# A change to a kernel

A Trainium2 kernel in raw Bass. Each change is traced through the code before it is run; then its result is given, and at the end why.

## The inputs

The reference program's inputs, by name, type and shape:

~~~text
L0_attn_x: float32 [1, 2048, 128]
L0_attn_ln_g: float32 [128]
L0_attn_ln_b: float32 [128]
L0_attn_w1_w: float32 [128, 128]
L0_attn_w1_b: float32 [128]
L0_attn_v1_w: float32 [128, 128]
L0_attn_v1_b: float32 [128]
L0_attn_w2_w: float32 [128, 128]
L0_attn_w2_b: float32 [128]
L0_attn_conv_w: float32 [128, 1, 3]
L0_attn_A_log: float32 [128, 16]
L0_attn_D_skip: float32 [128]
L0_attn_W_dt: float32 [128, 128]
L0_attn_b_dt: float32 [128]
L0_attn_W_B: float32 [128, 16]
L0_attn_W_C: float32 [128, 16]
L0_ffn_Wr: float32 [128, 8]
L0_ffn_br: float32 [8]
L0_ffn_W1: float32 [8, 128, 512]
L0_ffn_b1: float32 [8, 512]
L0_ffn_W2: float32 [8, 512, 128]
L0_ffn_b2: float32 [8, 128]
L0_c: float32 [1, 128]
L0_wmod: float32 [128, 768]
L1_attn_Wq: float32 [128, 128]
L1_attn_bq: float32 [128]
L1_attn_Wk: float32 [128, 128]
L1_attn_bk: float32 [128]
L1_attn_Wv: float32 [128, 128]
L1_attn_bv: float32 [128]
L1_attn_Wo: float32 [128, 128]
L1_attn_bo: float32 [128]
L1_ffn_router_w: float32 [8, 128]
L1_ffn_w1: float32 [8, 128, 512]
L1_ffn_w2: float32 [8, 512, 128]
L1_c: float32 [1, 128]
L1_wmod: float32 [128, 768]
~~~

## The kernel

This version passes the check below. Parts that the changes do not touch are left out, as marked.

~~~python
from contextlib import ExitStack
import numpy as np
import concourse.bass as bass
from concourse import mybir
F32 = mybir.dt.float32
BF16 = mybir.dt.bfloat16
ALU = mybir.AluOpType
ACT = mybir.ActivationFunctionType
AX = mybir.AxisListType
D = 128
L = 2048
C = 512
NC = L // C
TILES = L // 128
TPC = C // 128
HALF = L // 2
NS = 16
EPS = 1e-5
COLS = ["ln_g", "ln_b", "w1_b", "v1_b", "w2_b", "b_dt", "D_skip", "conv0", "conv1", "conv2",
        "c0", "c1", "bq", "bk", "bo", "part1", "part2"]
COL = {n: i for i, n in enumerate(COLS)}
A_LOG = len(COLS)
NCOLS = A_LOG + NS
MATS = ["w1", "v1", "w2", "W_dt", "W_BC", "WqT", "WkT", "WvT", "WoT", "ident", "mean", "group", "rotate", "bv_rows"]
MAT = {n: i for i, n in enumerate(MATS)}
SA, CA, GA, SB, CB, GB = range(6)
NE = 8
HC = 4
CAP = 308
REP = 128 // NE
ROUNDS = 8
I32 = mybir.dt.int32
NH = 16
HD = D // NH
UN = 4
KT = TILES
SCALE = float(HD) ** -0.5
THETA = 10000.0
SHIFT = 2
GROUP = 3 * HD
VM = 32
STACK_LOADS = 13
def maxima_stream():
    found = []
    for step in range(KT):
        found += [(step, "scores", (step, c)) for c in range(NC)]
        if step and step % 4 == 0:
            found.append((step, "row", step // 4 - 1))
    found.append((KT - 1, "row", 3))
    return found
STREAM = maxima_stream()
SN = len(STREAM)
RING = 3
assert SN % RING == 2
def build(nc, xT_in, cols_in, mats_in, wmod_in, bcsel_in, router_in, digits_in, cos_in, sin_in, zero_in, moe_in, out):
    with ExitStack() as ctx:
        def sb(name, shape, dt=F32):
            return ctx.enter_context(nc.sbuf_tensor(name, shape, dt))
        def phase():
            inner = ExitStack()
            return inner, lambda name, shape, dt=F32: inner.enter_context(nc.sbuf_tensor(name, shape, dt))
        def sem(name):
            return ctx.enter_context(nc.semaphore(name))
        psum = ctx.enter_context(nc.psum_tensor("psum", [128, 8, C], F32))
        def banks(b, n):
            return psum[:, b:b + n, :].rearrange("p b c -> p (b c)")
        cols = sb("cols", [128, NCOLS])
# ... lines 68 to 86 left out
        def col(name):
            return cols[:, COL[name]:COL[name] + 1]
        def mat(name):
            return mats[:, MAT[name], :]
        def modc(layer, j):
            return mod[:, 6 * layer + j:6 * layer + j + 1]
# ... lines 93 to 109 left out
        gates_dram = [nc.dram_tensor(f"gates_dram{n}", (NE, L), F32).ap() for n in range(2)]
        ident_b = sb("ident_b", [128, 128], BF16)
        tile_max = sb("tile_max", [128, KT, NC])
# ... lines 113 to 162 left out
        q_stack = attn_sb("q_stack", [128, UN, L], BF16)
# ... lines 164 to 168 left out
        parts_dram = [nc.dram_tensor(n, (128, 3, L), BF16).ap() for n in ("q_dram", "k_dram")]
        o_dram = nc.dram_tensor("o_dram", (128, NC, C), F32).ap()
        sums_dram = nc.dram_tensor("sums_dram", (NH, NC, C), F32).ap()
        inv_dram = nc.dram_tensor("inv_dram", (NH, L), F32).ap()
# ... lines 173 to 227 left out
        yv_ready = sem("yv_ready")
        w2_ps = sem("w2_ps")
        w2_o_ready = sem("w2_o_ready")
        thr_count_done = sem("thr_count_done")
        qk_ps, qk_raw, rot_ps = sem("qk_ps"), sem("qk_raw"), sem("rot_ps")
        tables_in = sem("tables_in")
        cos_ready, sin_ready, roped = sem("cos_ready"), sem("sin_ready"), sem("roped")
        hi_ready, rest_ready, mid_ready, lo_ready = (sem(n) for n in ("hi_ready", "rest_ready", "mid_ready", "lo_ready"))
        parts_stored = sem("parts_stored")
        stack_step, stacks_clear = sem("stack_step"), sem("stacks_clear")
        stack_in = [sem(f"stack_in{u}") for u in range(UN)]
        av_ps, v_pad, v_all_ready, v_head_ready = sem("av_ps"), sem("v_pad"), sem("v_all_ready"), sem("v_head_ready")
        s1_ps, s1_read, max_step, max_parts_ready = (sem(n) for n in ("s1_ps", "s1_read", "max_step", "max_parts_ready"))
        s2_ps, p_ready, pv_done, o_copied = (sem(n) for n in ("s2_ps", "p_ready", "pv_done", "o_copied"))
        o_stored = [sem(f"o_stored{k}") for k in range(2)]
        o_in, sums_in, inv_ready, inv_stored, inv_in = (sem(n) for n in ("o_in", "sums_in", "inv_ready", "inv_stored", "inv_in"))
        attn_ready, wo_ps, wo_o_ready = sem("attn_ready"), sem("wo_ps"), sem("wo_o_ready")
        names = ["logits_ready", "route_step", "exp_ready", "wide_ready", "rep_ps", "rep_ready", "thr_step",
                 "thr_counted", "gates_final", "gates_stored", "hid_ps", "hid_ready", "out_ps", "out_gated", "acc_done"]
        ms = []
        for layer in range(2):
            m = {n: sem(f"l{layer}_{n}") for n in names}
            m["weights_in"] = [sem(f"l{layer}_weights_in{k}") for k in range(2)]
            m["gates_in"] = [sem(f"l{layer}_gates_in{k}") for k in range(2)]
            ms.append(m)
        block = ctx.enter_context(nc.Block())
        def chunk(t, c):
            return t[:, c * C:(c + 1) * C]
        def half(t, hf):
            return t[:, hf * HALF:(hf + 1) * HALF]
        @block.sync
        def _(sp):
# ... lines 260 to 266 left out
            def moe(layer):
                m = ms[layer]
                w1_in, w2_in = moe_in[layer][:2]
                def weights(e, k):
                    at = bass.ds(e, 1)
                    sp.dma_start(w1s[:, k, :], w1_in[at].rearrange("o p f -> (o p) f")).then_inc(m["weights_in"][k], 16)
                    sp.dma_start(w2s[:, k, :, :], w2_in[at].rearrange("o p c d -> (o p) c d")).then_inc(m["weights_in"][k], 16)
                    if layer == 0:
                        b1_in, b2_in = moe_in[layer][2:]
                        sp.dma_start(b1s[:, k, :], b1_in[at].rearrange("o p c -> (o p) c")).then_inc(m["weights_in"][k], 16)
                        sp.dma_start(b2s[:, k, :], b2_in[at].rearrange("o p c -> (o p) c")).then_inc(m["weights_in"][k], 16)
                def gates(e, k):
                    sp.dma_start(gate_bc[:, k, :], gates_dram[layer][bass.ds(e, 1)].rearrange("o t -> (o t)").partition_broadcast(128)).then_inc(m["gates_in"][k], 16)
                if layer:
                    sp.wait_ge(ms[0]["out_gated"], 2 + NE * NC)
                for k in range(2):
                    weights(k, k)
                sp.wait_ge(m["rep_ready"] if layer else m["gates_final"], 1)
                final = gates_rep if layer else gate_valid
                for e in range(NE):
# ... lines 287 to 295 left out
            def attention():
# ... lines 297 to 299 left out
                for hf in range(2):
                    sp.wait_ge(lo_ready, 4 * hf + 4)
                    sp.wait_ge(mid_ready, 4 * hf + 4)
                    for j in range(2):
                        at = slice(hf * HALF, (hf + 1) * HALF)
                        sp.dma_start(parts_dram[j][:, :, at], qk_parts[j][:, :, at]).then_inc(parts_stored, 16)
                sp.wait_ge(parts_stored, 64)
                sp.wait_ge(stacks_clear, 1)
                def stack(h, u):
                    rows = bass.ds(h * HD, HD)
                    q, k = q_stack[:, u, :], k_stack[:, u, :]
                    sp.dma_start(q[0:SHIFT].bitcast(F32), zero_in).then_inc(stack_in[u], 16)
                    for a in range(3):
                        lo = SHIFT + a * GROUP
                        sp.dma_start(q[lo:lo + GROUP], parts_dram[0][rows].rearrange("i b t -> (i b) t")).then_inc(stack_in[u], 16)
                        for b in range(3):
                            sp.dma_start(k[lo + b:lo + GROUP:3], parts_dram[1][rows, a, :]).then_inc(stack_in[u], 16)
                def store(h, u):
                    sp.wait_ge(o_copied, h + 2)
                    for j in range(NC):
                        sp.dma_start(o_dram[bass.ds(h * HD, HD), j, :], o_sb[32 * j:32 * j + HD, u % 2, :]).then_inc(o_stored[u % 2], 16)
                        sp.dma_start(sums_dram[bass.ds(h, 1), j, :], o_sb[32 * j + HD:32 * j + HD + 1, u % 2, :]).then_inc(o_stored[u % 2], 16)
                for u in range(UN):
                    stack(u, u)
                with sp.Fori(0, NH // UN - 1) as i:
                    for u in range(UN):
                        h = i * UN + u
                        store(h, u)
                        sp.wait_ge(s2_ps, h * 2 * KT + 2 * KT)
                        stack(h + UN, u)
                for u in range(UN):
                    store(NH - UN + u, u)
                for k in range(2):
                    sp.wait_ge(o_stored[k], 128 * (NH // 2 + 1))
                sp.dma_start(sums[:], sums_dram.rearrange("h j t -> (h j t)").rearrange("(p t) -> p t", p=128)).then_inc(sums_in, 16)
                sp.dma_start(attnT[:], o_dram.rearrange("r j t -> r (j t)")).then_inc(o_in, 16)
# ... lines 336 to 347 left out
        def _(pe):
            mm = nc.tensor.matmul
            def modulation():
                pe.wait_ge(wmod_loaded, 16)
                pe.wait_ge(silu_c_ready, 1)
                for j in range(12):
                    i = mm(psum[:, 7, j:j + 1], wmod[:, j, :], silu_c[:, j // 6:j // 6 + 1],
                           start=True, stop=True)
                i.then_inc(mod_ps_ready, 1)
            def layer_norm(k, src):
                def mean(c):
                    n = NC * k + c
                    if k == 0:
                        pe.wait_ge(x_in[c], 16)
                    else:
                        pe.wait_ge(ln_in_ready, NC * (k - 1) + c + 1)
                    if n >= 2:
                        pe.wait_ge(ln_xc_ready, n - 1)
                    mm(psum[:, c % 2, :], mat("mean"), chunk(src, c), start=True, stop=True).then_inc(ln_mean_ready, 1)
                def var(c):
                    n = NC * k + c
                    pe.wait_ge(ln_sq_ready, n + 1)
                    if n >= 2:
                        pe.wait_ge(ln_xn_ready, n - 1)
                    for t in range(TPC):
                        i = mm(psum[:, 2 + c % 2, t:t + 1], ln_sq[:, c % 2, t * 128:(t + 1) * 128], mat("mean")[:, 0:1],
                               start=True, stop=True)
                    i.then_inc(ln_var_ready, 1)
                def spread_rstd(c):
                    n = NC * k + c
                    pe.wait_ge(ln_rstd_ready, n + 1)
                    for t in range(TPC):
                        i = mm(psum[:, 2 + c % 2, t * 128:(t + 1) * 128],
                               ln_rstd[:, c % 2, t:t + 1].to_broadcast([128, 128]), mat("ident"), start=True, stop=True)
                    i.then_inc(ln_bc_ready, 1)
# ... lines 383 to 388 left out
            def ssm_inputs():
                for c in range(NC):
# ... lines 391 to 394 left out
                    if c >= 2:
                        pe.wait_ge(v_ready, c - 1)
                    mm(psum[:, 6 + c % 2, :], mat("v1"), chunk(normT, c), start=True, stop=True).then_inc(v_ps, 1)
                pe.wait_ge(x1_ready, NC)
                pe.wait_ge(v_ready, NC)
                pe.wait_ge(ln_xn_ready, 2 * NC)
                for c in range(NC):
                    pe.wait_ge(u_ready, c + 1)
                    mm(psum[:, c, :], mat("W_dt"), chunk(uT, c), start=True, stop=True).then_inc(dt_ps, 1)
                    mm(psum[:, 4 + c, :], mat("W_BC"), chunk(uT, c), start=True, stop=True).then_inc(bc_ps, 1)
            def ssm_scan():
                def spread(bank, hf, column, done):
                    for j in range(2):
                        at = hf * HALF + j * C
                        i = mm(psum[:, bank + j, :], bcsel[:, bass.ds(column, 1)].to_broadcast([128, 128]),
                               bc_parts[:, at:at + C], start=True, stop=True)
                    i.then_inc(done, 1)
                def spread_b(hf, n, column):
                    pe.wait_ge(b_bc_used, n + 1)
                    spread(0, hf, column, b_bc_ready)
                def spread_c(hf, n, column):
                    pe.wait_ge(g_ready, n + 1)
                    spread(2, hf, column + NS, c_bc_ready)
                def add_y(hf, n, slot, last):
                    pe.wait_ge(g_ready, n + 2)
                    for j in range(2):
                        i = mm(psum[:, 4 + 2 * hf + j, :], mat("ident"), ssm_g[:, slot, j * C:(j + 1) * C],
                               start=False, stop=last, skip_group_check=True)
                    i.then_inc(y_added, 1)
                def state(hf, i, k, last=False):
                    n = i * 2 + (hf * NS + k)
                    column = i * 2 + k
                    spread_c(hf, n, column)
                    if not last:
                        spread_b(hf, n + 1, column + 1)
                    elif hf == 0:
                        spread_b(1, n + 1, 0)
                    add_y(hf, n, k, last)
# ... lines 433 to 447 left out
            def ssm_out():
                for c in range(NC):
                    pe.wait_ge(yv_ready, c // 2 + 1)
                    if c == 0:
                        pe.wait_ge(g_ready, 2 * NS + 1)
                    mm(psum[:, c, :], mat("w2"), chunk(yvT, c), start=True, stop=True).then_inc(w2_ps, 1)
            def route(layer, done):
                m = ms[layer]
# ... lines 456 to 468 left out
                if layer == 0:
                    with pe.Fori(0, ROUNDS) as r:
                        pe.wait_ge(m["thr_step"], r * 6 + 3)
                        mm(psum[:, 5, 0:1], mat("group"), thr_f["keep"][:], start=True, stop=True).then_inc(m["thr_counted"], 1)
            def experts(layer):
                m = ms[layer]
                pe.wait_ge(m["rep_ready"], 1)
                pe.sem_inc(m["out_ps"], 2)
                def up(i, k, tb):
                    n = i * 2 * NC + (k * NC + tb)
                    if tb == 0:
                        pe.wait_ge(m["weights_in"][k], (i + 1) * (64 if layer == 0 else 32))
                    for hc in range(HC):
                        pe.wait_ge(m["hid_ready"], n * HC + (hc + 1))
                        mm(psum[:, hc, :], w1s[:, k, hc * 128:(hc + 1) * 128], chunk(normT, tb),
                           start=True, stop=True).then_inc(m["hid_ps"], 1)
                def down(i, k, tb):
                    n = i * 2 * NC + (k * NC + tb)
                    pe.wait_ge(m["hid_ready"], n * HC + 2 * HC)
                    pe.wait_ge(m["out_gated"], n + 1)
                    for hc in range(HC):
                        j = mm(psum[:, 4 + tb % 2, :], w2s[:, k, hc, :], hidden[:, tb % 2, hc, :],
                               start=hc == 0, stop=hc == HC - 1)
                    j.then_inc(m["out_ps"], 1)
                def pair(i, last=False):
                    for q in range(2 * NC):
                        if q + 1 < 2 * NC:
                            up(i, (q + 1) // NC, (q + 1) % NC)
                        elif not last:
                            up(i + 1, 0, 0)
                        down(i, q // NC, q % NC)
# ... lines 500 to 503 left out
            def attention_inputs():
                done = 2 * NC
                pe.wait_ge(ln_xn_ready, 4 * NC)
                def project(m):
                    c, j = m // 2, m % 2
                    pe.wait_ge(normed_ready, done + c + 1)
                    if m >= 2:
                        pe.wait_ge(qk_raw, m - 1)
                    mm(psum[:, 4 + j, :], mat(("WqT", "WkT")[j]), chunk(normT, c), start=True, stop=True).then_inc(qk_ps, 1)
                def rotate(m):
                    c, j = m // 2, m % 2
                    pe.wait_ge(qk_raw, m + 1)
                    if m >= 2:
                        pe.wait_ge(sin_ready, m - 1)
                    mm(psum[:, 6 + j, :], mat("rotate"), chunk(qkT[j], c), start=True, stop=True).then_inc(rot_ps, 1)
                project(0)
                for m in range(2 * NC):
                    if m + 1 < 2 * NC:
                        project(m + 1)
                    rotate(m)
                for t in range(TILES):
                    mm(psum[:, t // TPC, (t % TPC) * 128:(t % TPC + 1) * 128], normT[:, t * 128:(t + 1) * 128], mat("WvT"),
                       start=True, stop=True).then_inc(av_ps, 1)
            def attention():
                pe.wait_ge(v_all_ready, TILES)
                pe.wait_ge(sin_ready, 2 * NC)
                pe.sem_inc(pv_done, 4)
                def ring(hs, p):
                    before = p - 3 if p >= RING else (-2, -1, -3)[p]
                    pe.wait_ge(s1_read, hs * SN + (before + 1 + RING))
                    return psum[:, 4 + p % RING, :]
                def maxima(hs, u, p):
                    step, kind, x = STREAM[p]
                    if p == 0:
                        pe.wait_ge(stack_in[u], (hs // UN if isinstance(hs, int) else hs_turn[0]) * (16 * STACK_LOADS) + 16 * STACK_LOADS)
                    bank = ring(hs, p)
                    if kind == "scores":
                        qt, c = x
                        i = mm(bank, q_stack[:, u, qt * 128:(qt + 1) * 128], k_stack[:, u, c * C:(c + 1) * C], start=True, stop=True)
                    else:
                        pe.wait_ge(max_parts_ready, hs * 4 + (x + 1))
                        for j in range(4):
                            i = mm(bank[0:SHIFT, j * 128:(j + 1) * 128], max_parts[:, x, j, :], ident_b[:], start=True, stop=True)
                    i.then_inc(s1_ps, 1)
                hs_turn = [0]
                def scores(h, u, t):
                    if t == 0:
                        pe.wait_ge(s1_read, h * SN + (SN + RING))
                    pe.wait_ge(p_ready, h * 2 * KT + (t + 1))
                    kt, b = t // 2, t % 2
                    for j in range(2):
                        at = b * HALF + j * C
                        i = mm(psum[:, 2 * b + j, :], k_stack[:, u, kt * 128:(kt + 1) * 128], q_stack[:, u, at:at + C], start=True, stop=True)
                    i.then_inc(s2_ps, 1)
                def values(h, u, kt):
                    if kt == 0:
                        pe.wait_ge(v_head_ready, h + 1)
                        pe.wait_ge(o_copied, h + 1)
                    pe.wait_ge(p_ready, h * 2 * KT + (2 * kt + 4))
                    for j in range(NC):
                        i = mm(psum[32 * j:32 * j + VM, 7, :], v_head[:, u, kt, :], probs[:, kt % 4, j * C:(j + 1) * C],
                               start=kt == 0, stop=kt == KT - 1)
                    i.then_inc(pv_done, 1)
                def head(h, u, following=True):
                    for kt in range(KT):
                        mine = [p for p in range(SN) if STREAM[p][0] == kt] if following else []
                        first, late = mine[:2], mine[2:]
                        scores(h, u, 2 * kt)
                        for p in first[:1]:
                            maxima(h + 1, (u + 1) % UN, p)
                        scores(h, u, 2 * kt + 1)
                        for p in first[1:]:
                            maxima(h + 1, (u + 1) % UN, p)
                        if kt:
                            values(h, u, kt - 1)
                        for p in late:
                            maxima(h + 1, (u + 1) % UN, p)
                    values(h, u, KT - 1)
                for p in range(SN):
                    maxima(0, 0, p)
                with pe.Fori(0, NH // UN - 1) as i:
                    for u in range(UN):
                        hs_turn[0] = i + 1 if u == UN - 1 else i
                        head(i * UN + u, u)
                for u in range(UN):
                    head(NH - UN + u, u, following=u < UN - 1)
            def attention_out():
                for c in range(NC):
                    pe.wait_ge(attn_ready, c + 1)
                    if c == 0:
                        pe.wait_ge(p_ready, 2 + 2 * KT * NH)
                    mm(psum[:, c, :], mat("WoT"), chunk(attnT, c), start=True, stop=True).then_inc(wo_ps, 1)
            pe.wait_ge(params_in, 48)
            modulation()
            layer_norm(0, xT)
            layer_norm(1, h0T)
            ssm_inputs()
            ssm_scan()
# ... lines 602 to 613 left out
        def _(act):
            f = nc.scalar.activation
            def modulation():
                act.dma_start(wmod[:], wmod_in).then_inc(wmod_loaded, 16)
                act.wait_ge(params_in, 48)
                f(silu_c[:], cols[:, COL["c0"]:COL["c0"] + 2], ACT.Silu).then_inc(silu_c_ready, 1)
            def layer_norm(k):
                def square(c):
                    n = NC * k + c
                    act.wait_ge(ln_xc_ready, n + 1)
                    if n >= 2:
                        act.wait_ge(ln_var_ready, n - 1)
                    f(ln_sq[:, c % 2, :], chunk(ln_xc, c), ACT.Square).then_inc(ln_sq_ready, 1)
                def std(c):
                    n = NC * k + c
                    act.wait_ge(ln_var_ready, n + 1)
                    if n >= 2:
                        act.wait_ge(ln_rstd_ready, n - 1)
                    f(ln_std[:, c % 2, :], psum[:, 2 + c % 2, 0:TPC], ACT.Sqrt, bias=eps_col[:]).then_inc(ln_std_ready, 1)
# ... lines 633 to 637 left out
            def ssm_inputs():
# ... lines 639 to 648 left out
                for hf in range(2):
                    act.wait_ge(dt_ps, 2 * hf + 2)
                    f(half(dt_x, hf), banks(2 * hf, 2), ACT.Identity, bias=col("b_dt")).then_inc(dt_x_ready, 1)
                    act.wait_ge(dt_x_ready, hf + 1)
                    f(half(dt_abs, hf), half(dt_x, hf), ACT.Abs).then_inc(dt_abs_ready, 1)
                    act.wait_ge(bc_ps, 2 * hf + 2)
                    f(half(bc_p1, hf), banks(4 + 2 * hf, 2), ACT.Identity).then_inc(bc_p1_ready, 1)
                for hf in range(2):
                    act.wait_ge(dt_abs_ready, hf + 1)
                    f(half(dt_z, hf), half(dt_abs, hf), ACT.Exp, scale=-1.0).then_inc(dt_z_ready, 1)
                    act.wait_ge(bc_r1_ready, hf + 1)
                    f(half(bc_p2, hf), half(bc_r1, hf), ACT.Identity).then_inc(bc_p2_ready, 1)
                for hf in range(2):
                    act.wait_ge(dt_w_ready, hf + 1)
                    f(half(dt_ln, hf), half(dt_w, hf), ACT.Ln).then_inc(dt_ln_ready, 1)
            def ssm_scan():
                act.wait_ge(negA_ready, 1)
                for hf in range(2):
                    act.wait_ge(dt_ready, hf + 1)
                    with act.Fori(0, NS // 2) as i:
                        for k in range(2):
                            act.wait_ge(scan_done, i * 2 + (hf * NS + k + 1))
                            f(ssm_dA[:, k, :], half(dtT, hf), ACT.Exp,
                              scale=negA[:, bass.ds(i * 2 + k, 1)]).then_inc(dA_ready, 1)
            def ssm_out():
                act.wait_ge(mod_ready, 2)
                for c in range(NC):
                    act.wait_ge(w2_ps, c + 1)
                    if c >= 2:
                        act.wait_ge(ln_in_ready, NC + c - 1)
                    f(proj_o[:, c % 2, :], psum[:, c, :], ACT.Identity, bias=gated_w2b[:],
                      scale=modc(0, GA)).then_inc(w2_o_ready, 1)
            def route(layer):
                m = ms[layer]
                act.wait_ge(m["route_step"], 3)
                f(rt["prob"][:], rt["logit"][:], ACT.Exp).then_inc(m["exp_ready"], 1)
                act.wait_ge(m["rep_ps"], 1)
                f(gates_rep[:], banks(0, 4), ACT.Identity).then_inc(m["rep_ready"], 1)
            def experts(layer):
                m = ms[layer]
# ... lines 689 to 701 left out
            def attention_inputs():
                def raw(m):
                    c, j = m // 2, m % 2
                    act.wait_ge(qk_ps, m + 1)
                    f(chunk(qkT[j], c), psum[:, 4 + j, :], ACT.Identity, bias=col(("bq", "bk")[j])).then_inc(qk_raw, 1)
                def hi(m):
                    c, j = m // 2, m % 2
                    act.wait_ge(roped, m + 1)
                    f(chunk(qk_parts[j][:, 0, :], c), chunk(qkT[j], c), ACT.Identity).then_inc(hi_ready, 1)
                def mid(m):
                    c, j = m // 2, m % 2
                    act.wait_ge(rest_ready, m + 1)
                    f(chunk(qk_parts[j][:, 1, :], c), qk_rest[:, m % 2, :], ACT.Identity).then_inc(mid_ready, 1)
                raw(0)
                raw(1)
                for m in range(2 * NC + 1):
                    if m + 2 < 2 * NC:
                        raw(m + 2)
                    if m < 2 * NC:
                        hi(m)
                    if m:
                        mid(m - 1)
            def attention():
                act.sem_inc(p_ready, 2)
                act.sem_inc(o_copied, 1)
                for k in range(2):
                    act.sem_inc(o_stored[k], 128)
                def head(h, u, turn):
                    for t in range(2 * KT):
                        kt, b = t // 2, t % 2
                        act.wait_ge(s2_ps, h * 2 * KT + (t + 1))
                        if b == 0:
                            act.wait_ge(pv_done, h * KT + (kt + 1))
                        f(probs[:, kt % 4, b * HALF:(b + 1) * HALF], banks(2 * b, 2), ACT.Exp, scale=SCALE).then_inc(p_ready, 1)
                    act.wait_ge(pv_done, h * KT + (KT + 4))
                    act.wait_ge(o_stored[u % 2], turn * 256 + 128 * (u // 2 + 1))
                    f(o_sb[:, u % 2, :], psum[:, 7, :], ACT.Identity).then_inc(o_copied, 1)
                with act.Fori(0, NH // UN) as i:
                    for u in range(UN):
                        head(i * UN + u, u, i)
            def attention_out():
                for c in range(NC):
                    act.wait_ge(wo_ps, c + 1)
                    if c >= 2:
                        act.wait_ge(ln_in_ready, 3 * NC + c - 1)
                    f(proj_o[:, c % 2, :], psum[:, c, :], ACT.Identity, bias=gated_bo[:],
                      scale=modc(1, GA)).then_inc(wo_o_ready, 1)
            modulation()
            layer_norm(0)
            layer_norm(1)
            ssm_inputs()
            ssm_scan()
            ssm_out()
# ... lines 755 to 765 left out
        def _(pool):
# ... lines 767 to 780 left out
            def attention_inputs():
# ... lines 782 to 784 left out
                pool.wait_ge(stack_step, 2)
                g.memset(k_stack[0:SHIFT], -1.0).then_inc(stacks_clear, 1)
                pool.wait_ge(tables_in, 32)
                for m in range(2 * NC):
# ... lines 789 to 795 left out
            def attention():
                pool.wait_ge(v_pad, 2)
                pool.wait_ge(v_all_ready, TILES)
                def head(h, u):
                    g.tensor_copy(v_head[:, u, :, 0:HD + 1], v_all[:, :, bass.ds(h, 1), :].rearrange("p k o d -> p k (o d)")).then_inc(v_head_ready, 1)
                for u in range(UN):
                    head(u, u)
                with pool.Fori(1, NH // UN) as i:
                    for u in range(UN):
                        pool.wait_ge(pv_done, i * (UN * KT) + (KT * (u - UN + 1) + 4))
                        head(i * UN + u, u)
            experts(0)
# ... lines 808 to 811 left out
        def _(dve):
            v = nc.vector
            def modulation():
# ... lines 815 to 833 left out
                dve.wait_ge(mod_step, 5)
                v.scalar_tensor_tensor(gates, size, 0.25, sign, ALU.max, ALU.mult).then_inc(mod_step, 1)
                dve.wait_ge(mod_step, 6)
                v.tensor_tensor(gated_bo[:], col("bo"), modc(1, GA), ALU.mult).then_inc(mod_ready, 1)
                v.tensor_tensor(gated_w2b[:], col("w2_b"), modc(0, GA), ALU.mult).then_inc(mod_ready, 1)
            def layer_norm(k, src, dst, scale, bias, ready):
                def centre(c):
                    n = NC * k + c
                    dve.wait_ge(ln_mean_ready, n + 1)
                    v.tensor_tensor(chunk(ln_xc, c), chunk(src, c), psum[:, c % 2, :], ALU.subtract).then_inc(ln_xc_ready, 1)
                def rstd(c):
                    n = NC * k + c
                    dve.wait_ge(ln_std_ready, n + 1)
                    v.reciprocal(ln_rstd[:, c % 2, :], ln_std[:, c % 2, :]).then_inc(ln_rstd_ready, 1)
                def scaled(c):
                    n = NC * k + c
                    s = c % 2
                    dve.wait_ge(ln_bc_ready, n + 1)
                    v.tensor_tensor(ln_xn[:, s, :], chunk(ln_xc, c), psum[:, 2 + s, :], ALU.mult).then_inc(ln_xn_ready, 1)
                    dve.wait_ge(ln_xn_ready, n + 1)
                    v.tensor_scalar(chunk(dst, c), ln_xn[:, s, :], scale, bias, ALU.mult, ALU.add).then_inc(ready, 1)
# ... lines 855 to 860 left out
            def ssm_inputs():
                dve.wait_ge(pad_ready, 2)
                for c in range(NC):
                    s, at = c % 2, c * C
                    dve.wait_ge(x1_ready, min(c + 2, NC))
                    v.tensor_scalar(conv_a[:, s, :], x1pad[:, at:at + C], col("conv0"), None, ALU.mult).then_inc(conv_step, 1)
                    dve.wait_ge(conv_step, 2 * c + 1)
                    v.scalar_tensor_tensor(conv_b[:, s, :], x1pad[:, at + 1:at + 1 + C], col("conv1"), conv_a[:, s, :],
# ... lines 869 to 895 left out
            def ssm_scan():
# ... lines 897 to 901 left out
                for hf in range(2):
                    with dve.Fori(0, NS // 2) as i:
                        for k in range(2):
# ... lines 905 to 919 left out
                            v.tensor_tensor(ssm_g[:, k, :], ssm_h[:, k, :], banks(2, 2), ALU.mult).then_inc(g_ready, 1)
                            v.tensor_copy(ssm_carry[:, at], ssm_h[:, k, HALF - 1:HALF]).then_inc(carry_done, 1)
                    dve.wait_ge(y_added, 2 + NS * (hf + 1))
                    v.tensor_tensor(half(yvT, hf), banks(4 + 2 * hf, 2), half(vT, hf), ALU.mult).then_inc(yv_ready, 1)
            def residual(ready, base):
                for c in range(NC):
                    dve.wait_ge(ready, c + 1)
                    v.tensor_tensor(chunk(xT, c), chunk(xT, c), proj_o[:, c % 2, :], ALU.add).then_inc(ln_in_ready, 1)
# ... lines 928 to 930 left out
                def step(i):
                    steps[0] += 1
                    i.then_inc(m["route_step"], 1)
                    dve.wait_ge(m["route_step"], steps[0])
                def wide(t):
                    return t[:].unsqueeze(2).to_broadcast([128, TILES, NE])
                def each(t):
                    return t.unsqueeze(1).to_broadcast([128, TILES, NE])
# ... lines 939 to 950 left out
                def best(src, top, out):
                    step(v.tensor_reduce(rs[top][:], rt[src][:], AX.X, ALU.max))
                    step(v.tensor_tensor(rt["eq"][:], rt[src][:], wide(rs[top]), ALU.is_equal))
                    step(v.tensor_tensor(rt["eq"][:], rt["eq"][:], each(expert_no), ALU.mult))
                    step(v.tensor_reduce(rs["no"][:], rt["eq"][:], AX.X, ALU.min))
                    step(v.tensor_tensor(rt[out][:], wide(rs["no"]), each(expert_no), ALU.is_equal))
# ... lines 957 to 966 left out
            def keep_capacity():
# ... lines 968 to 970 left out
                with dve.Fori(0, ROUNDS) as r:
                    at = bass.ds(r, 1)
                    dve.wait_ge(m["thr_step"], r * 6 + 1)
                    v.tensor_tensor(thr["try"][:], thr["low"][:], digits[:, at], ALU.bitwise_or).then_inc(m["thr_step"], 1)
                    dve.wait_ge(m["thr_step"], r * 6 + 2)
                    v.tensor_scalar(gate_eq[:], gates_rep[:], thr["try"][:].bitcast(F32), None, ALU.is_ge,
# ... lines 977 to 979 left out
                    dve.wait_ge(m["thr_counted"], r + 1)
                    v.tensor_scalar(thr["add"][:], psum[:, 5, 0:1], -1.0, digit_size[:, at], ALU.add, ALU.mult).then_inc(m["thr_step"], 1)
                    dve.wait_ge(m["thr_step"], r * 6 + 4)
                    v.tensor_tensor(thr["low"][:], thr["low"][:], thr["add"][:], ALU.bitwise_or).then_inc(m["thr_step"], 3)
                low = thr["low"][:].bitcast(F32)
                base = [ROUNDS * 6 + 1]
                def step(i):
                    base[0] += 1
                    i.then_inc(m["thr_step"], 1)
                    dve.wait_ge(m["thr_step"], base[0])
# ... lines 990 to 1019 left out
                def rope(m):
                    c, j = m // 2, m % 2
                    dve.wait_ge(rot_ps, m + 1)
                    v.tensor_tensor(rope_sin[:, m % 2, :], psum[:, 6 + j, :], chunk(sinT, c), ALU.mult).then_inc(sin_ready, 1)
                    dve.wait_ge(sin_ready, m + 1)
                    dve.wait_ge(cos_ready, m + 1)
                    v.tensor_tensor(chunk(qkT[j], c), rope_cos[:, m % 2, :], rope_sin[:, m % 2, :], ALU.add).then_inc(roped, 1)
                def rest(m):
                    c, j = m // 2, m % 2
                    if m >= 2:
                        dve.wait_ge(lo_ready, m - 1)
                    dve.wait_ge(hi_ready, m + 1)
                    dve.wait_ge(roped, m + 1)
                    v.tensor_tensor(qk_rest[:, m % 2, :], chunk(qkT[j], c), chunk(qk_parts[j][:, 0, :], c), ALU.subtract).then_inc(rest_ready, 1)
                def low(m):
                    c, j = m // 2, m % 2
                    dve.wait_ge(mid_ready, m + 1)
                    dve.wait_ge(rest_ready, m + 1)
                    v.tensor_tensor(chunk(qk_parts[j][:, 2, :], c), qk_rest[:, m % 2, :], chunk(qk_parts[j][:, 1, :], c), ALU.subtract).then_inc(lo_ready, 1)
# ... lines 1039 to 1044 left out
                        low(m - 2)
                dve.wait_ge(v_pad, 2)
                bv = mat("bv_rows").rearrange("p (h d) -> p h d", h=NH)
                for t in range(TILES):
                    dve.wait_ge(av_ps, TPC * (t // TPC) + TPC)
                    src = psum[:, t // TPC, (t % TPC) * 128:(t % TPC + 1) * 128].rearrange("p (h d) -> p h d", h=NH)
                    v.tensor_tensor(v_all[:, t, :, 0:HD], src, bv, ALU.add).then_inc(v_all_ready, 1)
            def attention():
                dve.sem_inc(s1_read, RING)
                def head(hs, u):
                    for p in range(SN):
                        step, kind, x = STREAM[p]
                        dve.wait_ge(s1_ps, hs * SN + (p + 1))
                        bank = psum[:, 4 + p % RING, :]
                        if kind == "scores":
                            qt, c = x
                            v.tensor_reduce(tile_max[:, qt, c:c + 1], bank, AX.X, ALU.max).then_inc(s1_read, 1)
                        else:
                            v.tensor_copy(q_stack[0:SHIFT, u, x * C:(x + 1) * C], bank[0:SHIFT]).then_inc(s1_read, 1)
                        if kind == "scores" and qt % 4 == 3 and c == NC - 1:
                            g = qt // 4
                            dve.wait_ge(s1_read, hs * SN + (p + 1 + RING))
                            v.tensor_reduce(row_max[:, g, :], tile_max[:, 4 * g:4 * g + 4, :], AX.X, ALU.max).then_inc(max_step, 1)
                            dve.wait_ge(max_step, hs * 8 + (2 * g + 1))
                            v.tensor_copy(max_parts[:, g, :, 0], row_max[:, g, :]).then_inc(max_step, 1)
                            dve.wait_ge(max_step, hs * 8 + (2 * g + 2))
                            v.tensor_tensor(max_parts[:, g, :, 1], row_max[:, g, :], max_parts[:, g, :, 0], ALU.subtract).then_inc(max_parts_ready, 1)
                with dve.Fori(0, NH // UN) as i:
                    for u in range(UN):
                        head(i * UN + u, u)
                dve.wait_ge(sums_in, 16)
                v.reciprocal(sums[:], sums[:]).then_inc(inv_ready, 1)
                dve.wait_ge(inv_in, 16 * HD)
                dve.wait_ge(o_in, 16)
# ... lines 1079 to 1098 left out
def kernel(**inputs):
# ... lines 1100 to 1108 left out
    angles = np.tile(np.repeat(np.arange(L, dtype=np.float32)[:, None] * inv_freq[None, :], 2, axis=1), (1, NH)).T
# ... lines 1110 to 1148 left out
    ins = {k: nc.dram_tensor(k, a.shape, mybir.dt.from_np(a.dtype), kind="ExternalInput").ap() for k, a in arrays.items()}
    moe_in = [[ins.pop(n) for n in e] for e in expert_arrays]
    out = nc.dram_tensor("outT", (128, L), F32, kind="ExternalOutput").ap()
# ... lines 1152 to 1155 left out
~~~

## The check

Each version is built for the chip and then run in the instruction-level simulator with its race detector on. The run must end, and the outputs must be finite and agree with the reference within bounds. A version can fail by a data race, a semaphore race, a deadlock, NaN or inf, wrong values, a read of memory that it has not written, or a refusal by the build. The simulator fills memory that was never written with NaN and refuses most reads of bytes that still belong to an earlier tile.

## Change 1, to the kernel above

~~~diff
--- before.py
+++ after.py
@@ -46,12 +46,15 @@
         found += [(step, "scores", (step, c)) for c in range(NC)]
         if step and step % 4 == 0:
             found.append((step, "row", step // 4 - 1))
-    found.append((KT - 1, "row", 3))
+    found.append((KT, "row", KT // 4 - 1))
     return found
 STREAM = maxima_stream()
 SN = len(STREAM)
 RING = 3
 assert SN % RING == 2
+SCORES = KT * NC
+ROWS = KT // 4
+AHEAD = 2
 def build(nc, xT_in, cols_in, mats_in, wmod_in, bcsel_in, router_in, digits_in, cos_in, sin_in, zero_in, moe_in, out):
     with ExitStack() as ctx:
         def sb(name, shape, dt=F32):
@@ -237,7 +240,7 @@
         stack_step, stacks_clear = sem("stack_step"), sem("stacks_clear")
         stack_in = [sem(f"stack_in{u}") for u in range(UN)]
         av_ps, v_pad, v_all_ready, v_head_ready = sem("av_ps"), sem("v_pad"), sem("v_all_ready"), sem("v_head_ready")
-        s1_ps, s1_read, max_step, max_parts_ready = (sem(n) for n in ("s1_ps", "s1_read", "max_step", "max_parts_ready"))
+        s1_ps, s1_read, row_copied, max_step, max_parts_ready = (sem(n) for n in ("s1_ps", "s1_read", "row_copied", "max_step", "max_parts_ready"))
         s2_ps, p_ready, pv_done, o_copied = (sem(n) for n in ("s2_ps", "p_ready", "pv_done", "o_copied"))
         o_stored = [sem(f"o_stored{k}") for k in range(2)]
         o_in, sums_in, inv_ready, inv_stored, inv_in = (sem(n) for n in ("o_in", "sums_in", "inv_ready", "inv_stored", "inv_in"))
@@ -529,13 +532,18 @@
                 pe.wait_ge(sin_ready, 2 * NC)
                 pe.sem_inc(pv_done, 4)
                 def ring(hs, p):
-                    before = p - 3 if p >= RING else (-2, -1, -3)[p]
-                    pe.wait_ge(s1_read, hs * SN + (before + 1 + RING))
+                    before = p - RING if p >= RING else (SN - 2, SN - 1, SN - 3)[p]
+                    heads = 0 if p >= RING else 1
+                    if STREAM[before][1] == "row":
+                        pe.wait_ge(row_copied, hs * ROWS + (STREAM[before][2] + 1 + ROWS * (1 - heads)))
+                    else:
+                        qt, c = STREAM[before][2]
+                        pe.wait_ge(s1_read, hs * SCORES + (qt * NC + c + 1 + RING - SCORES * heads))
                     return psum[:, 4 + p % RING, :]
-                def maxima(hs, u, p):
+                def maxima(hs, u, p, turn=0):
                     step, kind, x = STREAM[p]
                     if p == 0:
-                        pe.wait_ge(stack_in[u], (hs // UN if isinstance(hs, int) else hs_turn[0]) * (16 * STACK_LOADS) + 16 * STACK_LOADS)
+                        pe.wait_ge(stack_in[u], turn * (16 * STACK_LOADS) + 16 * STACK_LOADS)
                     bank = ring(hs, p)
                     if kind == "scores":
                         qt, c = x
@@ -545,10 +553,9 @@
                         for j in range(4):
                             i = mm(bank[0:SHIFT, j * 128:(j + 1) * 128], max_parts[:, x, j, :], ident_b[:], start=True, stop=True)
                     i.then_inc(s1_ps, 1)
-                hs_turn = [0]
                 def scores(h, u, t):
                     if t == 0:
-                        pe.wait_ge(s1_read, h * SN + (SN + RING))
+                        pe.wait_ge(row_copied, h * ROWS + 2 * ROWS)
                     pe.wait_ge(p_ready, h * 2 * KT + (t + 1))
                     kt, b = t // 2, t % 2
                     for j in range(2):
@@ -564,29 +571,36 @@
                         i = mm(psum[32 * j:32 * j + VM, 7, :], v_head[:, u, kt, :], probs[:, kt % 4, j * C:(j + 1) * C],
                                start=kt == 0, stop=kt == KT - 1)
                     i.then_inc(pv_done, 1)
-                def head(h, u, following=True):
+                def head(h, u, turn, following=NH):
                     for kt in range(KT):
-                        mine = [p for p in range(SN) if STREAM[p][0] == kt] if following else []
-                        first, late = mine[:2], mine[2:]
+                        s = kt + AHEAD
+                        mine = [(1, p) for p in range(SN) if STREAM[p][0] == s]
+                        if s >= KT:
+                            mine += [(2, p) for p in range(SN) if STREAM[p][0] == s - KT]
+                        mine = [(d, p) for d, p in mine if d <= following]
+                        def take(n):
+                            for d, p in mine[:n]:
+                                maxima(h + d, (u + d) % UN, p, turn + (u + d) // UN)
+                            del mine[:n]
+                        late = s == KT
                         scores(h, u, 2 * kt)
-                        for p in first[:1]:
-                            maxima(h + 1, (u + 1) % UN, p)
+                        take(0 if late else 1)
                         scores(h, u, 2 * kt + 1)
-                        for p in first[1:]:
-                            maxima(h + 1, (u + 1) % UN, p)
+                        take(0 if late else 1)
                         if kt:
                             values(h, u, kt - 1)
-                        for p in late:
-                            maxima(h + 1, (u + 1) % UN, p)
+                        take(len(mine))
                     values(h, u, KT - 1)
                 for p in range(SN):
                     maxima(0, 0, p)
+                for p in range(SN):
+                    if STREAM[p][0] < AHEAD:
+                        maxima(1, 1, p)
                 with pe.Fori(0, NH // UN - 1) as i:
                     for u in range(UN):
-                        hs_turn[0] = i + 1 if u == UN - 1 else i
-                        head(i * UN + u, u)
+                        head(i * UN + u, u, i)
                 for u in range(UN):
-                    head(NH - UN + u, u, following=u < UN - 1)
+                    head(NH - UN + u, u, NH // UN - 1, following=UN - 1 - u)
             def attention_out():
                 for c in range(NC):
                     pe.wait_ge(attn_ready, c + 1)
@@ -726,19 +740,33 @@
                 act.sem_inc(o_copied, 1)
                 for k in range(2):
                     act.sem_inc(o_stored[k], 128)
-                def head(h, u, turn):
+                def row(hs, u, p):
+                    act.wait_ge(s1_ps, hs * SN + (p + 1))
+                    x = STREAM[p][2]
+                    f(q_stack[0:SHIFT, u, x * C:(x + 1) * C], psum[0:SHIFT, 4 + p % RING, :], ACT.Identity).then_inc(row_copied, 1)
+                def head(h, u, turn, following=True):
                     for t in range(2 * KT):
                         kt, b = t // 2, t % 2
                         act.wait_ge(s2_ps, h * 2 * KT + (t + 1))
                         if b == 0:
                             act.wait_ge(pv_done, h * KT + (kt + 1))
                         f(probs[:, kt % 4, b * HALF:(b + 1) * HALF], banks(2 * b, 2), ACT.Exp, scale=SCALE).then_inc(p_ready, 1)
+                        for p in range(SN):
+                            at = 2 * (STREAM[p][0] - AHEAD) + (1 if STREAM[p][0] == KT else 2)
+                            if following and STREAM[p][1] == "row" and t == at:
+                                row(h + 1, (u + 1) % UN, p)
                     act.wait_ge(pv_done, h * KT + (KT + 4))
                     act.wait_ge(o_stored[u % 2], turn * 256 + 128 * (u // 2 + 1))
                     f(o_sb[:, u % 2, :], psum[:, 7, :], ACT.Identity).then_inc(o_copied, 1)
-                with act.Fori(0, NH // UN) as i:
+                act.sem_inc(row_copied, ROWS)
+                for p in range(SN):
+                    if STREAM[p][1] == "row":
+                        row(0, 0, p)
+                with act.Fori(0, NH // UN - 1) as i:
                     for u in range(UN):
                         head(i * UN + u, u, i)
+                for u in range(UN):
+                    head(NH - UN + u, u, NH // UN - 1, following=u < UN - 1)
             def attention_out():
                 for c in range(NC):
                     act.wait_ge(wo_ps, c + 1)
@@ -1054,16 +1082,14 @@
                 def head(hs, u):
                     for p in range(SN):
                         step, kind, x = STREAM[p]
+                        if kind == "row":
+                            continue
+                        qt, c = x
                         dve.wait_ge(s1_ps, hs * SN + (p + 1))
-                        bank = psum[:, 4 + p % RING, :]
-                        if kind == "scores":
-                            qt, c = x
-                            v.tensor_reduce(tile_max[:, qt, c:c + 1], bank, AX.X, ALU.max).then_inc(s1_read, 1)
-                        else:
-                            v.tensor_copy(q_stack[0:SHIFT, u, x * C:(x + 1) * C], bank[0:SHIFT]).then_inc(s1_read, 1)
-                        if kind == "scores" and qt % 4 == 3 and c == NC - 1:
+                        v.tensor_reduce(tile_max[:, qt, c:c + 1], psum[:, 4 + p % RING, :], AX.X, ALU.max).then_inc(s1_read, 1)
+                        if qt % 4 == 3 and c == NC - 1:
                             g = qt // 4
-                            dve.wait_ge(s1_read, hs * SN + (p + 1 + RING))
+                            dve.wait_ge(s1_read, hs * SCORES + ((qt + 1) * NC + RING))
                             v.tensor_reduce(row_max[:, g, :], tile_max[:, 4 * g:4 * g + 4, :], AX.X, ALU.max).then_inc(max_step, 1)
                             dve.wait_ge(max_step, hs * 8 + (2 * g + 1))
                             v.tensor_copy(max_parts[:, g, :, 0], row_max[:, g, :]).then_inc(max_step, 1)
~~~

### Trace

1. The diff, in order.
- Stream: the last row entry is tagged step 16 instead of 15. `SCORES`=64, `ROWS`=4 and `AHEAD`=2 are new.
- Semaphores: `row_copied` is added.
- PE `ring`: it waits on `s1_read` or `row_copied`, over banks 4 to 6.
- PE `maxima`: it takes `turn` for `stack_in[u]`, and `hs_turn` is gone.
- PE `scores`: the t==0 wait moves to `row_copied`.
- PE `head` and its callers: maxima run two steps further ahead, reaching head h+2.
- ACT: new `row` copies PSUM to `q_stack[0:2]`. The loop is 3 trips plus four unrolled heads.
- DVE: row copies are dropped, and `s1_read` now counts 64 per head.

2. Stream positions. Steps 0 to 4 start at p=4s. Row 0 is p20, row 1 is p37 (after 33 to 36), row 2 is p54, step 15 is p63 to 66, and row 3 is p67. SN=68 and 68%3=2, so the assertion holds. The last users of banks 4, 5 and 6 in a head are p66, p67 and p65, which match `(SN - 2, SN - 1, SN - 3)`.

3. Counts in `ring`. `s1_read` starts at 3 and gains 64 per head.
- Head 0, p3: before is p0, and the wait is 0+0+1+3=4, met by DVE's first reduction.
- Head 0, p0: before is p66 (qt 15, c 3), giving 64+3-64=3, met by the seed. p2 gives 2.
- Head 5, p0: 320+3=323=3+5*64, meaning all of head 4 is read.
- `row_copied` starts at 4. Head 0, p1 needs 0+3+1=4. Head 1, p1 needs 8=4+4. Head 0, p23 (before p20) needs 0+1+4=5, the first copy.
- Head 15, p57 (before p54) needs 60+3+4=67=4+60+3.

All values agree, and no constant goes negative.

4. Does PE issue every stream entry once and in order? DVE and ACT both use `hs * SN + (p + 1)`, so this matters. The prologue issues head 0 p0 to p67, then head 1 steps 0 and 1 (p0 to p7). Head 0 at kt=0 has s=2, so head 1 continues with p8. At kt=13, s=15 gives p63 to 66. At kt=14, s=16 gives (1,p67) then (2,p0..3). At kt=15, s=17 gives (2,p4..7). The next head resumes head 2 at p8. In the tail, `following` is 3, 2, 1, 0: h=13 still issues d=2 (head 15), h=14 issues only head 15, and h=15 issues nothing. The order is linear and complete.

5. `stack_in` turns. `turn + (u + d) // UN` for h=4i+2, d=2 gives slot 0, turn i+1, so the wait is 208(i+1)+208. A stack makes 1+3*(1+3)=13 loads of 16, or 208. Head 4's load is needed at head 2, kt=14. SP issues it after `store(0,0)` (`o_copied`>=2, head 0 copied) and `s2_ps`>=32. Head 0 is finished on PE by then, and its ACT copy depends on nothing PE does later. Later turns repeat this with head h-2. The extra lead therefore still fits four slots.

6. Can the ACT row copy block PE in a cycle? For row 0, at=2*(4-2)+2=6. PE issues p20 at the end of kt=2, before scores(6). ACT runs exp 6, then waits for p20, already ahead in PE order. PE needs that copy at p23. In kt=3 the order is scores(6), p21, scores(7), p22, values(2), p23. scores(7) needs `p_ready` 32h+8, seed 2 plus exps 0 to 5. values(2) needs the same 8. Exp 6 needs scores(6) and `pv_done` 16h+4, the previous head done. All of this precedes p23, so there is no cycle. Rows 1 and 2 have at=14 and 22 with consumers p40 and p57 in kt=7 and kt=11, again third in their group.

7. Row 3, the odd case. at=2*14+1=29. At kt=14 `late` is true: scores(28), scores(29), values(13), then p67, p0, p1 and on. values(13) needs `p_ready` 32h+30, exps up to 27, so it does not wait for the row. Exp 29 needs scores(29), issued earlier. ACT then waits for p67, which needs `max_parts_ready` from DVE, and DVE depends only on PE's p66. p1 of head h+2 waits for `row_copied`, supplied after exp 29. With at=30, ACT would need scores(30), which PE issues only after p1. The special value 1 avoids that cycle.

8. Prologue on ACT. `act.sem_inc(row_copied, ROWS)` comes first, then four copies for head 0. PE's p23, p40, p57 and head 1's p1 wait for them, and scores(0) waits for 0+8=4+4. ACT is not waiting for any exp at this point. The looped and tail heads copy rows for h+1 up to 15, and h=15 has `following` False. Total: 4+64=68, while head 15's scores need 60+8=68.

9. `q_stack[0:2]` ordering. Row x overwrites queries 512x to 512x+511, that is qt 4x to 4x+3. Row 0 is copied after `s1_ps` for p20, and PE's matmuls complete in program order (the Trainium skill, TensorE page), so reads by qt 0 to 3 are over. The zero load was awaited through `stack_in[u]` before p0. The next zero load waits for all `s2_ps` of the head, and those scores waited for all four copies. Every access to those bytes is ordered.

10. Bank conflicts. ACT reads p20 in bank 6 while DVE may read p21 in bank 4 and p22 in bank 5. PE's p23 in bank 6 waits for the copy. The Trainium skill's PSUM page makes same-bank overlap an error; here each bank has one reader between PE writes. Scores and exps use banks 0 to 3, values bank 7.

11. Waits removed on DVE and PE. Does the reduction into `row_max` still see all of `tile_max`? The wait is 64hs+4(qt+1)+3: for head 0, qt 3 it is 19=3+16, right. `max_parts[g]` of head hs+1 is rewritten after `s1_ps` for its p15 or later, past head hs's row g matmul. That same chain (row matmul waits `max_parts_ready`, DVE waits `s1_ps`) orders `row_max` reuse. The old scores wait on all `s1_read` is implied: row 3 follows `max_parts_ready`, which follows DVE's wait for all 64 reads.

12. Legality. ACT reads fp32 PSUM at partition 0 and writes bf16 SBUF; both are allowed. Identity sits in every table set by the ScalarE page, so exps are undisturbed. The copied values are the same two rows DVE wrote before. `ssm_scan`, `moe` and the partly hidden start of attention on SP are not altered by the diff; the total of semaphores cannot be formed, and one is added.

13. Weighing. No fault was found in order, counts or values. The riskiest new access is ACT's row 3 copy between exp 29 and exp 30, with p1 of head h+2 waiting on it; `(1 if STREAM[p][0] == KT else 2)` together with `take(0 if late else 1)` closes it. The forecast is that the version passes.

Verdict before the run: it passes the check (chance of passing: 91 in 100).

### Result

The version passed the check.

## Why change 1 passed

A near version deadlocked:

~~~text
DeadlockException: Deadlock detected!
simulate(): machine quiescent with 8 timeline(s) still parked — deadlock:
  Core 0: PE waits for ACT, ACT waits for PE.
  The program has branches, so an instruction said to be still to come may never run.
  Core 0: PE is stuck at I-2258 (Matmult, kernel.py:550): row_copied (Sem186) is 11 and must be >= 12. ACT I-6115 (Activation, kernel.py:746) adds 1 on each pass of its loop, and ACT is stuck in that loop at I-6253; 27 more instructions would add to it.
[cut]
~~~

From that version to this one:

~~~diff
--- before.py
+++ after.py
@@ -753,5 +753,6 @@
                         f(probs[:, kt % 4, b * HALF:(b + 1) * HALF], banks(2 * b, 2), ACT.Exp, scale=SCALE).then_inc(p_ready, 1)
                         for p in range(SN):
-                            if following and b == 0 and STREAM[p][1] == "row" and STREAM[p][0] - AHEAD + 1 == kt:
+                            at = 2 * (STREAM[p][0] - AHEAD) + (1 if STREAM[p][0] == KT else 2)
+                            if following and STREAM[p][1] == "row" and t == at:
                                 row(h + 1, (u + 1) % UN, p)
                     act.wait_ge(pv_done, h * KT + (KT + 4))
~~~

The tightest place is the copy of row 3. During head h, PE at kt=14 has `late` true: it issues scores(28), scores(29) and values(13), then p67 of head h+1 and p0, p1 of head h+2. That p1 reuses bank 5, last held by p67, so `ring` waits for `row_copied` to reach 4(h+2)+4. Only ACT's copy of row 3 supplies that value, and scores(30) stands behind p1 in PE's order.

`at = 2 * (STREAM[p][0] - AHEAD) + (1 if STREAM[p][0] == KT else 2)` gives 29 for row 3, so ACT copies after exp 29, whose scores PE has already issued. Rows 0, 1 and 2 keep t=6, 14 and 22 in both versions.

The near version asked for `b == 0` and kt = 16-2+1 = 15, so t=30. Exp 30 needs scores(30), and scores(30) comes after p1. The message fits: PE's wait for 12 is 4·2+4, p1 of head 2 during head 0. The 11 is the seed 4, four copies of head 0 and three of head 1. ACT's stuck instruction I-6253 is likely exp 30; the message does not name it so. The deciding rule comes from the code: each engine takes its instructions in order, and the two orders formed a cycle.

The trace in hindsight. The forecast was right. Step 7 decided it: it derived t=29 for row 3 and stated that "With at=30, ACT would need scores(30), which PE issues only after p1", which is the cycle the near version's run shows. Step 3's formula gives 12 for head 2's p1, the value in the message. The result settles, for the simulator, the doubts about the four-slot lead in step 5 and the query-row ordering in step 9. Step 12 names left-out parts, and the verdict does not rest on them. Nothing here was run on a chip.

To carry over. When a copy that frees a PSUM ring bank moves to an engine that also consumes another product of PE, check for each such copy, the wrap-around one above all, that everything ahead of it on that engine needs only matmuls PE issues before it waits for that bank.
